# A change to a kernel

A Trainium2 kernel in raw Bass. Each change is traced through the code before it is run; then its result is given, and at the end why.

## The inputs

From the reference program:

~~~python
kernel_name = 'mk_conv_attn_hybrid_d4_conv_nchw512_r4_3b1ea1'
~~~

The reference program's inputs, by name, type and shape:

~~~text
x: float32 [256, 128, 7, 7]
L0_conv_gamma: float32 [128]
L0_conv_beta: float32 [128]
L0_conv_w_qkv: float32 [128, 384]
L0_conv_rel_table: float32 [13, 13, 8]
L0_conv_w_out: float32 [128, 128]
L0_conv_b_out: float32 [128]
L1_conv_gn_scale: float32 [128]
L1_conv_gn_bias: float32 [128]
L1_conv_wq: float32 [128, 128]
L1_conv_bq: float32 [128]
L1_conv_wk: float32 [128, 128]
L1_conv_bk: float32 [128]
L1_conv_wv: float32 [128, 128]
L1_conv_bv: float32 [128]
L1_conv_wp: float32 [128, 128]
L1_conv_bp: float32 [128]
L2_ffn_Wg: float32 [128, 8]
L2_ffn_bg: float32 [8]
L2_ffn_W1: float32 [8, 128, 192]
L2_ffn_b1: float32 [8, 192]
L2_ffn_W2: float32 [8, 192, 128]
L2_ffn_b2: float32 [8, 128]
L3_attn_Wq: float32 [128, 128]
L3_attn_bq: float32 [128]
L3_attn_Wk: float32 [128, 128]
L3_attn_bk: float32 [128]
L3_attn_Wv: float32 [128, 128]
L3_attn_bv: float32 [128]
L3_ffn_Wr: float32 [8, 128]
L3_ffn_br: float32 [8]
L3_ffn_W1: float32 [8, 128, 512]
L3_ffn_b1: float32 [8, 512]
L3_ffn_W2: float32 [8, 512, 128]
L3_ffn_b2: float32 [8, 128]
~~~

## The kernel

This version passes the check below. Parts that the changes do not touch are left out, as marked.

~~~python
from contextlib import ExitStack
import concourse.bass as bass
from concourse import mybir
F32 = mybir.dt.float32
F32R = mybir.dt.float32r
U32 = mybir.dt.uint32
I32 = mybir.dt.int32
BF16 = mybir.dt.bfloat16
ALU = mybir.AluOpType
ACT = mybir.ActivationFunctionType
AX_X = mybir.AxisListType.X
C = 128
# ... lines 13 to 28 left out
TOKENS = IMAGES * N
BLOCK = 512
# ... lines 31 to 33 left out
NBLK = (2 * TOKENS + EXPERTS * (BLOCK - 1)) // BLOCK
# ... lines 35 to 40 left out
def over_groups(eng, body, head=2, tail=2):
    for g in range(head):
        body(g, g % 2)
    with eng.Fori(head // 2, (NG - tail) // 2) as i:
# ... lines 45 to 95 left out
def heads_phase(nc, sh, kind, weights, x_in, later=()):
# ... lines 97 to 99 left out
    offs = [HEADS * sum(widths[:i]) for i in range(len(scales))]
    SW = HEADS * sum(widths)
# ... lines 102 to 109 left out
        sem = ctx.enter_context(PhaseSemaphores(nc, kind))
# ... lines 111 to 587 left out
def over_steps(eng, body, lead, lag=1, turn=4):
# ... lines 589 to 591 left out
    with eng.Fori(4 // turn, stop // turn) as i:
# ... lines 593 to 612 left out
        sem = ctx.enter_context(PhaseSemaphores(nc, kind))
# ... lines 614 to 977 left out
def scales_phase(nc, sh, weights):
# ... lines 979 to 984 left out
    with ExitStack() as ctx:
# ... lines 986 to 989 left out
        sem = ctx.enter_context(PhaseSemaphores(nc, "scales"))
# ... lines 991 to 1027 left out
        PR = [t for row in pr for t in row]
# ... lines 1029 to 1412 left out
                act.activation(dst, src, ACT.Copy).then_inc(v_left, 1)
            def body(s):
                for p in range(PAIRS):
                    if p == 0:
                        inverse(s.ahead(2))
                        k_out(s.ahead(1), (3,))
                    if p == 2:
                        o_out(s.ahead(-3))
                    expo(*pair(s, p, 1))
                    turned(*pair(s, p, -9))
                    if p == 0:
                        arrange(s.ahead(1))
                    if p == 1:
                        lowered(s.ahead(-1))
                        v_out(s.ahead(-1))
                    if p == 2:
                        q_out(s.ahead(2))
                        square(s.ahead(3))
                        k_out(s.ahead(2), (0,))
                    if p == 3:
                        k_out(s.ahead(2), (1, 2))
                        logvar(s.ahead(3))
            over_steps(act, body, LEAD, LATE)
class Experts:
    def __init__(self, hidden):
        self.hidden = hidden
        self.part = C if hidden % C == 0 else 96
        self.chunks = hidden // self.part
        self.half = hidden + self.chunks * C
        self.bias_at = 2 * self.half
        self.width = 2 * self.half + self.chunks + 1
MOE2, MOE3 = Experts(192), Experts(512)
def tiles_of(c):
    return range(c * CHUNK, min(TILES, (c + 1) * CHUNK))
def chunk_tiles():
    sizes = [4] * 24 + [2]
    starts = [sum(sizes[:i]) for i in range(len(sizes))]
# ... lines 1450 to 1455 stand in the diff
QUAD = 4
class Dispatch:
    NR = 3
    def __init__(self, nc, sh, sb, sem, kind, e, wsplit, rows_dram, xt, small):
        self.sh, self.e, self.wsplit, self.rows_dram, self.xt, self.small = sh, e, wsplit, rows_dram, xt, small
        self.wg, self.bg = (sh.wg2, sh.bg2) if kind == "d2" else (sh.wg3, sh.bg3)
        self.w_in, self.bias_in = (sh.inputs["L2_ffn_W"], sh.inputs["L2_ffn_b"]) if kind == "d2" else (sh.inputs["L3_ffn_W"], sh.inputs["L3_ffn_b"])
        self.wgc = sb("wgc", [C, EXPERTS])
        self.below, self.ones, self.base16 = sb("below", [C, C], BF16), sb("ones", [C, C], BF16), sb("base16", [C, EXPERTS], BF16)
        self.below_f, self.ones_f = sb("below_f", [C, C]), sb("ones_f", [C, C])
        self.base8, self.tokens = sb("base8", [C, EXPERTS]), sb("tokens", [C, TILES])
        self.upto8, self.steps, self.blocks = sb("upto8", [C, EXPERTS * EXPERTS]), sb("steps", [C, STEPS]), sb("blocks", [C, NBLK])
        self.pad = sb("pad", [C, BLOCK // C, ROW])
        self.raw = [sb(f"raw{i}", [C, e.half]) for i in range(2)]
        self.wh, self.wl = [sb(f"wh{i}", [C, e.half], F32R) for i in range(2)], [sb(f"wl{i}", [C, e.half]) for i in range(2)]
        self.st, self.mv = sb("dst", [C, QUAD, 6]), [sb(f"mv{i}", [C, QUAD, 2]) for i in range(2)]
        self.rs = [sb(f"drs{i}", [C, WIDE]) for i in range(2)]
        self.nm = [sb(f"nm{i}", [C, QUAD]) for i in range(2)]
        self.row = [sb(f"row{i}", [C, WIDE, ROW]) for i in range(self.NR)]
        self.lg = sb("lg", [C, WIDE, EXPERTS])
        self.top, self.idx = sb("top", [C, WIDE, 8]), sb("idx", [C, WIDE, 8], U32)
        self.idf = [sb(f"idf{i}", [C, WIDE, 2]) for i in range(2)]
        self.pick = [sb(f"pick{i}", [C, WIDE, 2, EXPERTS]) for i in range(2)]
        self.seen = [sb(f"seen{i}", [C, WIDE, EXPERTS], BF16) for i in range(2)]
        self.count = [sb(f"count{i}", [C, EXPERTS], BF16) for i in range(2)]
        self.more = sb("more", [C, EXPERTS])
        self.gap, self.ex, self.den = sb("gap", [C, WIDE]), sb("ex", [C, WIDE]), sb("den", [C, WIDE])
        self.at = sb("at", [C, WIDE, 2, EXPERTS])
        self.spot = sb("spot", [C, WIDE, 2])
        self.pos = [sb(f"pos{i}", [C, WIDE, 2], U32) for i in range(self.NR)]
        self.total, self.offs = sb("total", [C, EXPERTS]), sb("offs", [C, EXPERTS], I32)
        self.over, self.full = sb("over", [C, EXPERTS, STEPS]), sb("full", [C, EXPERTS])
        self.ends8, self.ends = sb("ends8", [C, EXPERTS, EXPERTS]), sb("ends", [C, EXPERTS])
        self.past, self.gone = sb("past", [C, NBLK, EXPERTS]), sb("gone", [C, NBLK, EXPERTS])
        self.begun, self.where = sb("begun", [C, NBLK]), sb("where", [C, NBLK])
        self.loaded, self.ready, self.centred = sem("loaded"), sem("ready"), sem("centred_gate")
        self.raw_loaded = [sem(f"raw_loaded{i}") for i in range(2)]
        self.high, self.low = sem("w_high"), sem("w_low")
        self.w_stored = [sem(f"w_stored{i}") for i in range(2)]
        self.b_stored = sem("b_stored")
        self.xt_mm, self.log_mm, self.stat, self.mean_var = sem("turned"), sem("logits"), sem("stats"), sem("mean_var")
        self.ln_done, self.rs_done, self.nm_done, self.normed = sem("logvar_d"), sem("rstd_d"), sem("negmean"), sem("normed_d")
        self.scaled, self.biased, self.top_done, self.idx_done = sem("scaled"), sem("biased"), sem("top"), sem("index")
        self.idf_done, self.pick_done, self.seen_done, self.more_done = sem("indexf"), sem("picked"), sem("seen"), sem("more")
        self.count_done, self.pos_mm = sem("counted"), sem("pos_mm")
# ... lines 1501 to 1510 stand in the diff
                         (self.upto8, "c_upto8"), (self.steps, "c_steps"), (self.blocks, "c_blocks")):
            sp.dma_start(dst[:, :], self.sh.inputs[src]).then_inc(self.loaded, 16)
        sp.dma_start(self.pad[:, :, :], self.sh.inputs["c_pad"]).then_inc(self.loaded, 16)
        sp.dma_start(wsplit[:, :, e.bias_at:e.width], self.bias_in).then_inc(self.b_stored, 16)
        for x in range(EXPERTS + 1):
            if x < EXPERTS:
                if x >= 2:
                    sp.wait_ge(self.low, x - 1)
                sp.dma_start(self.raw[x % 2][:, :], self.w_in[x]).then_inc(self.raw_loaded[x % 2], 16)
            if x >= 1:
                sp.wait_ge(self.low, x)
                sp.dma_start(wsplit[x - 1, :, 0:e.half], self.wh[(x - 1) % 2][:, :].bitcast(F32)).then_inc(self.w_stored[(x - 1) % 2], 16)
                sp.dma_start(wsplit[x - 1, :, e.half:2 * e.half], self.wl[(x - 1) % 2][:, :]).then_inc(self.w_stored[(x - 1) % 2], 16)
    def pads(self, sp):
        sp.wait_ge(self.loaded, 16 * 8)
        spare = self.rows_dram[EXPERTS * REGION:EXPERTS * REGION + BLOCK].rearrange("(t p) c -> p t c", p=C)
        sp.dma_start(spare, self.pad[:, :, :]).then_inc(self.padded, 16)
        sp.wait_ge(self.tab, 2)
        for x in range(EXPERTS):
            n = sp.value_load(self.offs[0:1, x:x + 1], min_val=0, max_val=EXPERTS * REGION - BLOCK)
            sp.dma_start(self.rows_dram[bass.ds(n, BLOCK)].rearrange("(t p) c -> p t c", p=C), self.pad[:, :, :]).then_inc(self.padded, 16)
        for j in range(2):
            sp.wait_ge(self.w_stored[j], 32 * EXPERTS // 2)
        sp.wait_ge(self.b_stored, 16)
        sp.wait_ge(self.padded, 16 * (EXPERTS + 1))
    def centre_gate(self, pe):
        pe.matmul(self.small[:, 0:EXPERTS], self.sh.centre_w[:, :], self.wg[:, :], start=True, stop=True).then_inc(self.centred, 1)
        pe.wait_ge(self.ready, 5)
    def turn(self, pe, q):
        c, t0, nt, o = QUADS[q]
        if q >= len(self.xt):
            pe.wait_ge(self.normed, q - len(self.xt) + 1)
        for i in range(nt):
            last = pe.transpose(self.xt[q % len(self.xt)][:, i * C:(i + 1) * C], self.sh.X[:, (t0 + i) * C:(t0 + i + 1) * C], self.sh.ident[:, :])
        last.then_inc(self.xt_mm, 1)
    def logits(self, pe, c, placed):
        t0, nt = CHUNKS[c]
# ... lines 1548 to 1557 left out
    def positions(self, pe, c, scaled):
        nt = CHUNKS[c][1]
        out = self.ranks(nt)
        flat = self.seen[c % 2][:, 0:nt, :].rearrange("p t e -> p (t e)")
        pe.wait_ge(self.scaled, scaled)
        if c >= 1:
            pe.wait_ge(self.at_done, c)
        pe.wait_ge(self.seen_done, c + 1)
        pe.wait_ge(self.count_done, c + 1)
        pe.matmul(out, self.below[:, :], flat, start=True, stop=False, skip_group_check=True)
        pe.matmul(out, self.ones[:, :], self.count[c % 2][:, :][:, None, :].to_broadcast([C, nt, EXPERTS]), start=False, stop=False,
                  skip_group_check=True)
        for d in range(1, nt):
            pe.matmul(out[:, d * EXPERTS:], self.ones[:, :], flat[:, 0:(nt - d) * EXPERTS], start=False, stop=False, skip_group_check=True)
        pe.matmul(out, self.ones[:, :], self.base16[:, :][:, None, :].to_broadcast([C, nt, EXPERTS]), start=False, stop=True,
                  skip_group_check=True).then_inc(self.pos_mm, 1)
    def totals(self, pe):
        n = len(CHUNKS)
        pe.wait_ge(self.count_done, n + 1)
        pe.wait_ge(self.at_done, n)
        pe.matmul(self.small[:, 0:EXPERTS], self.ones[:, :], self.count[n % 2][:, :], start=True, stop=True).then_inc(self.total_mm, 1)
    def split_high(self, act, x):
        act.wait_ge(self.raw_loaded[x % 2], 16 * (x // 2 + 1))
        if x >= 2:
            act.wait_ge(self.w_stored[x % 2], 32 * (x // 2))
        act.activation(self.wh[x % 2][:, :], self.raw[x % 2][:, :], ACT.Copy).then_inc(self.high, 1)
    def rstd(self, act, q):
        c, t0, nt, o = QUADS[q]
        rs = self.rs[c % 2][:, o:o + nt]
        act.wait_ge(self.mean_var, q + 1)
        if c >= 2:
            act.wait_ge(self.normed, LAST_QUAD[c - 2] + 1)
            act.wait_ge(self.scaled, c - 1)
            act.wait_ge(self.nm_done, LAST_QUAD[c - 2] + 1)
        act.activation(rs, self.mv[q % 2][:, 0:nt, 1], ACT.Ln, bias=self.sh.eps5[:, 0:1]).then_inc(self.ln_done, 1)
        act.wait_ge(self.ln_done, q + 1)
        act.activation(rs, rs, ACT.Exp, scale=-0.5).then_inc(self.rs_done, 1)
    def norm(self, act, q):
        c, t0, nt, o = QUADS[q]
        j = c % self.NR
# ... lines 1598 to 1604 stand in the diff
        last.then_inc(self.normed, 1)
    def gate(self, act, c):
        nt = CHUNKS[c][1]
        act.wait_ge(self.gap_done, c + 1)
        if c >= 1:
            act.wait_ge(self.den_done, c)
            act.wait_ge(self.col_done, c)
        act.activation(self.ex[:, 0:nt], self.gap[:, 0:nt], ACT.Exp).then_inc(self.ex_done, 1)
    def names(self, act, c):
        t0, nt = CHUNKS[c]
# ... lines 1615 to 1621 stand in the diff
    def prepare(self, dve):
        dve.memset(self.count[0][:, :], 0.0).then_inc(self.count_done, 1)
        dve.memset(self.base16[:, :], 0.0).then_inc(self.ready, 1)
        dve.wait_ge(self.loaded, 16 * 8)
        dve.wait_ge(self.ready, 1)
        dve.tensor_copy(self.base16[0:1, :], self.base8[0:1, :]).then_inc(self.ready, 1)
        dve.tensor_copy(self.below[:, :], self.below_f[:, :]).then_inc(self.ready, 1)
        dve.tensor_copy(self.ones[:, :], self.ones_f[:, :]).then_inc(self.ready, 1)
        dve.wait_ge(self.centred, 1)
        dve.tensor_copy(self.wgc[:, :], self.small[:, 0:EXPERTS]).then_inc(self.ready, 1)
    def split_low(self, dve, x):
        dve.wait_ge(self.high, x + 1)
        if x >= 2:
            dve.wait_ge(self.w_stored[x % 2], 32 * (x // 2))
        dve.tensor_tensor(self.wl[x % 2][:, :], self.raw[x % 2][:, :], self.wh[x % 2][:, :].bitcast(F32), ALU.subtract).then_inc(self.low, 1)
    def stats(self, dve, q):
        c, t0, nt, o = QUADS[q]
        xt = self.xt[q % len(self.xt)]
        dve.wait_ge(self.xt_mm, q + 1)
        if q >= 1:
            dve.wait_ge(self.mean_var, q)
        for i in range(nt):
            last = dve.bn_stats(self.st[:, i, :], xt[:, i * C:(i + 1) * C])
        last.then_inc(self.stat, 1)
        dve.wait_ge(self.stat, q + 1)
        if q >= 2:
            dve.wait_ge(self.ln_done, q - 1)
            dve.wait_ge(self.nm_done, q - 1)
        for i in range(nt):
            last = dve.bn_aggr(self.mv[q % 2][:, i, :], self.st[:, i, :])
        last.then_inc(self.mean_var, 1)
    def negmean(self, dve, q):
        c, t0, nt, o = QUADS[q]
        dve.wait_ge(self.rs_done, q + 1)
        if q >= 2:
            dve.wait_ge(self.normed, q - 1)
        dve.scalar_tensor_tensor(out=self.nm[q % 2][:, 0:nt], in0=self.mv[q % 2][:, 0:nt, 0], scalar=-1.0, in1=self.rs[c % 2][:, o:o + nt],
                                 op0=ALU.mult, op1=ALU.mult).then_inc(self.nm_done, 1)
    def scale(self, dve, c):
        nt = CHUNKS[c][1]
# ... lines 1662 to 1667 left out
    def choose(self, dve, c):
        nt, h = CHUNKS[c][1], c % 2
# ... lines 1670 to 1677 left out
            last = dve.max(top[:, i, :], lg[:, i, :])
        last.then_inc(self.top_done, 1)
        dve.wait_ge(self.top_done, c + 1)
        if c >= 1:
            dve.wait_ge(self.idf_done, c)
            dve.wait_ge(self.ex_done, c)
        dve.tensor_tensor(self.gap[:, 0:nt], top[:, 0:nt, 1], top[:, 0:nt, 0], ALU.subtract).then_inc(self.gap_done, 1)
        for i in range(nt):
            last = dve.max_index(idx[:, i, :], top[:, i, :], lg[:, i, :])
        last.then_inc(self.idx_done, 1)
        dve.wait_ge(self.idx_done, c + 1)
        if c >= 2:
            dve.wait_ge(self.named, 2 * c - 2)
        dve.tensor_copy(idf[:, 0:nt, :], idx[:, 0:nt, 0:2]).then_inc(self.idf_done, 1)
        dve.wait_ge(self.idf_done, c + 1)
        if c >= 2:
            dve.wait_ge(self.at_done, c - 1)
        dve.tensor_tensor(pick[:, 0:nt, :, :], self.sh.iota8[:, :][:, None, None, :].to_broadcast(pairs),
                          idf[:, 0:nt, :][:, :, :, None].to_broadcast(pairs), ALU.is_equal).then_inc(self.pick_done, 1)
        dve.wait_ge(self.pick_done, c + 1)
        if c >= 2:
            dve.wait_ge(self.pos_mm, c - 1)
            dve.wait_ge(self.more_done, c - 1)
        dve.tensor_tensor(seen[:, 0:nt, :], pick[:, 0:nt, 0, :], pick[:, 0:nt, 1, :], ALU.add).then_inc(self.seen_done, 1)
        dve.wait_ge(self.seen_done, c + 1)
        dve.wait_ge(self.count_done, c + 1)
        dve.tensor_reduce(self.more[:, :], seen[:, 0:nt, :].rearrange("p t e -> p e t"), AX_X, ALU.add).then_inc(self.more_done, 1)
        dve.wait_ge(self.more_done, c + 1)
        if c >= 1:
            dve.wait_ge(self.pos_mm, c)
        dve.tensor_tensor(self.count[1 - h][:, :], self.count[h][:, :], self.more[:, :], ALU.add).then_inc(self.count_done, 1)
    def weigh(self, dve, c):
        nt, j = CHUNKS[c][1], c % self.NR
        row = self.row[j]
        dve.wait_ge(self.ex_done, c + 1)
        if c >= 1:
            dve.wait_ge(self.g0_done, c)
# ... lines 1715 to 1721 stand in the diff
                                 op0=ALU.add, op1=ALU.mult).then_inc(self.col_done, 1)
    def place(self, dve, c):
        nt, j, h = CHUNKS[c][1], c % self.NR, c % 2
        dve.wait_ge(self.pos_mm, c + 1)
        if c >= 1:
            dve.wait_ge(self.spot_done, c)
        dve.tensor_tensor(self.at[:, 0:nt, :, :], self.pick[h][:, 0:nt, :, :],
                          self.ranks(nt).rearrange("p (t e) -> p t e", e=EXPERTS)[:, :, None, :].to_broadcast([C, nt, 2, EXPERTS]),
                          ALU.mult).then_inc(self.at_done, 1)
        dve.wait_ge(self.at_done, c + 1)
        if c >= 1:
# ... lines 1733 to 1739 stand in the diff
        sh, tab = self.sh, self.tab
        per_block = [C, NBLK, EXPERTS]
        total, full, ends, begun, where = self.total, self.full, self.ends, self.begun, self.where
        dve.wait_ge(self.total_mm, 1)
        dve.tensor_copy(total[:, :], self.small[:, 0:EXPERTS]).then_inc(tab, 1)
        dve.wait_ge(tab, 1)
        dve.tensor_tensor(self.offs[:, :], total[:, :], self.base8[:, :], ALU.add).then_inc(tab, 1)
        dve.tensor_tensor(self.over[:, :, :], total[:, :][:, :, None].to_broadcast([C, EXPERTS, STEPS]),
                          self.steps[:, :][:, None, :].to_broadcast([C, EXPERTS, STEPS]), ALU.is_gt).then_inc(tab, 1)
        dve.wait_ge(tab, 3)
        dve.tensor_reduce(full[:, :], self.over[:, :, :], AX_X, ALU.add).then_inc(tab, 1)
        dve.wait_ge(tab, 4)
        dve.tensor_tensor(self.ends8[:, :, :], self.upto8[:, :].rearrange("p (e f) -> p e f", f=EXPERTS),
                          full[:, :][:, None, :].to_broadcast([C, EXPERTS, EXPERTS]), ALU.mult).then_inc(tab, 1)
        dve.wait_ge(tab, 5)
        dve.tensor_reduce(ends[:, :], self.ends8[:, :, :], AX_X, ALU.add).then_inc(tab, 1)
        dve.wait_ge(tab, 6)
        dve.tensor_tensor(self.past[:, :, :], self.blocks[:, :][:, :, None].to_broadcast(per_block),
                          ends[:, :][:, None, :].to_broadcast(per_block), ALU.is_ge).then_inc(tab, 1)
        dve.wait_ge(tab, 7)
        dve.tensor_reduce(sh.blk_e[:, :], self.past[:, :, :], AX_X, ALU.add).then_inc(tab, 1)
        dve.tensor_tensor(self.gone[:, :, :], self.past[:, :, :], full[:, :][:, None, :].to_broadcast(per_block), ALU.mult).then_inc(tab, 1)
        dve.wait_ge(tab, 9)
        dve.tensor_reduce(begun[:, :], self.gone[:, :, :], AX_X, ALU.add).then_inc(tab, 1)
        dve.wait_ge(tab, 10)
        dve.tensor_tensor(begun[:, :], self.blocks[:, :], begun[:, :], ALU.subtract).then_inc(tab, 1)
        dve.tensor_scalar(where[:, :], sh.blk_e[:, :], float(REGION), None, ALU.mult).then_inc(tab, 1)
        dve.wait_ge(tab, 12)
        dve.scalar_tensor_tensor(out=where[:, :], in0=begun[:, :], scalar=float(BLOCK), in1=where[:, :], op0=ALU.mult,
                                 op1=ALU.add).then_inc(tab, 1)
        dve.wait_ge(tab, 13)
        dve.tensor_scalar(sh.blk_row[:, :], where[:, :], float(EXPERTS * REGION), None, ALU.min).then_inc(tab, 1)
        dve.tensor_scalar(sh.blk_w[:, :], sh.blk_e[:, :], float(EXPERTS - 1), None, ALU.min).then_inc(tab, 1)
        dve.wait_ge(tab, 15)
    def scatter(self, pool, c):
        nt, j = CHUNKS[c][1], c % self.NR
        pool.wait_ge(self.pos_done, c + 1)
        pool.wait_ge(self.normed, LAST_QUAD[c] + 1)
        pool.wait_ge(self.col_done, c + 1)
# ... lines 1779 to 1789 stand in the diff
        while groups_done(step) * T < (t0 + nt) * C:
            step += 1
        turns.append(step)
        step += 1
    return turns
def token_dispatch_phase(nc, sh, kind, e, wsplit, rows_dram):
    X, ident = sh.X, sh.ident
    LEAD = 4
    with ExitStack() as ctx:
        def sb(name, shape, dt=F32):
            return ctx.enter_context(nc.sbuf_tensor(f"{kind}_{name}", shape, dt))
        def ps(name, shape):
            return ctx.enter_context(nc.psum_tensor(f"{kind}_{name}", shape, F32))
        sem = ctx.enter_context(PhaseSemaphores(nc, kind))
        cps = [ps(f"cen{i}", [C, 512]) for i in range(2)]
        st, tps, sps, ops_ = ps("st", [C, 512]), ps("turn", [C, 512]), ps("sps", [C, 512]), ps("ops", [C, 512])
        d = Dispatch(nc, sh, sb, sem, kind, e, wsplit, rows_dram, [ps("xt", [C, 512])], ps("small", [C, 512]))
        sq, rs = sb("sq", [C, T]), sb("rs", [C, T])
        xn = [sb(f"xn{i}", [C, GI, B1]) for i in range(2)]
        vt = [sb(f"vt{i}", [R, 4, C]) for i in range(4)]
        sc = sb("sc", [R, PAIRS, N])
        pr = [sb(f"pr{i}", [R, PAIRS, B1]) for i in range(2)]
        mx, sm = sb("mx", [R, PAIRS]), sb("sm", [R, PAIRS])
        rc = [sb(f"rc{i}", [R, PAIRS]) for i in range(2)]
        pt = [sb(f"pt{i}", [C, 2, 2, 2, N]) for i in range(2)]
        zeroed = sem("zeroed")
        mean_done, sq_done, var_done, ln_done, rs_done, xn_done = (
            sem("mean"), sem("squared"), sem("variance"), sem("logvar"), sem("rstd"), sem("normed"))
        v_mm, v_done, s_mm, max_done, sub_done, exp_done = sem("v_mm"), sem("v_out"), sem("s_mm"), sem("maxed"), sem("shifted"), sem("exped")
        sum_done, rec_done, prob_done = sem("summed"), sem("recip"), sem("probs")
        t_mm, t_done, pv_mm, res_done = sem("t_mm"), sem("t_out"), sem("pv_mm"), sem("residual")
        turns = sorting_steps(lambda step: max(0, min(NG, step - 1)))
        last_step = turns[-1] + 3
        block = ctx.enter_context(nc.Block())
        def images(ap):
            return ap.rearrange("c (b n) -> c b n", n=N)
        def group(g):
            return 0 <= g < NG
# ... lines 1828 to 1836 left out
        def _(pe):
# ... lines 1838 to 1885 left out
            for s in range(-LEAD, last_step):
# ... lines 1887 to 1892 left out
                for c in chunks(s - 2):
                    d.positions(pe, c, len([k for k in range(len(CHUNKS)) if turns[LAST_QUAD[k]] <= s - 1]))
# ... lines 1895 to 1904 left out
                for c in chunks(s):
                    d.logits(pe, c, len([k for k in range(len(CHUNKS)) if turns[LAST_QUAD[k]] <= s - 2]))
# ... lines 1907 to 2029 left out
        def _(pool):
            for c in range(len(CHUNKS)):
                d.scatter(pool, c)
            d.all_sent(pool)
def dispatch_phase(nc, sh, kind, e, wsplit, rows_dram):
    with ExitStack() as ctx:
# ... lines 2036 to 2039 left out
        sem = ctx.enter_context(PhaseSemaphores(nc, kind))
# ... lines 2041 to 2062 left out
            d.totals(pe)
        @block.scalar
        def _(act):
            act.preload_act_table_set(EXP_SET)
            for s in range(last):
                for c in chunks(s - 2):
                    d.gate(act, c)
                    d.names(act, c)
                for q in quads(s - 1):
                    d.rstd(act, q)
                    d.norm(act, q)
                if 1 <= s <= EXPERTS:
                    d.split_high(act, s - 1)
        @block.vector
        def _(dve):
            d.prepare(dve)
            for s in range(last):
                for q in quads(s - 1):
                    d.negmean(dve, q)
                for c in chunks(s - 2):
                    d.weigh(dve, c)
                    d.place(dve, c)
                for c in chunks(s - 1):
                    d.scale(dve, c)
                    d.choose(dve, c)
                for q in quads(s):
                    d.stats(dve, q)
                if 1 <= s <= EXPERTS:
                    d.split_low(dve, s - 1)
            d.table(dve)
        @block.gpsimd
        def _(pool):
            for c in range(len(CHUNKS)):
                d.scatter(pool, c)
            d.all_sent(pool)
def blocks_phase(nc, sh, kind, e, func, wsplit, rows_dram, y_dram):
    ident = sh.ident
    K, P, H = e.chunks, e.part, e.hidden
    S = BLOCK // C
    LAG = 2
    NW, NX, NH, NY = 3, 3, 4, 3
    with ExitStack() as ctx:
        def sb(name, shape, dt=F32):
            return ctx.enter_context(nc.sbuf_tensor(f"{kind}_{name}", shape, dt))
        def ps(name, shape):
            return ctx.enter_context(nc.psum_tensor(f"{kind}_{name}", shape, F32))
        sem = ctx.enter_context(PhaseSemaphores(nc, kind))
        xps = ps("xps", [C, BLOCK])
        hps = [ps(f"hps{i}", [C, BLOCK]) for i in range(3)]
        yps = [ps(f"yps{i}", [C, BLOCK]) for i in range(2)]
        tps = [ps(f"tps{i}", [C, S, C]) for i in range(2)]
        w = [sb(f"w{i}", [C, e.width], F32R) for i in range(NW)]
        xb = [sb(f"xb{i}", [C, S, ROW]) for i in range(NX)]
        xh, xl = [sb(f"xh{i}", [C, BLOCK], F32R) for i in range(2)], [sb(f"xl{i}", [C, BLOCK], F32R) for i in range(2)]
        ah = [sb(f"ah{i}", [C, BLOCK]) for i in range(NH)]
        hh, hl = [sb(f"hh{i}", [C, BLOCK], F32R) for i in range(NH)], [sb(f"hl{i}", [C, BLOCK], F32R) for i in range(NH)]
        ys = [sb(f"ys{i}", [C, BLOCK]) for i in range(2)]
        yr = [sb(f"yr{i}", [C, S, C]) for i in range(NY)]
        second = sb("second", [C, S])
        gate = [sb(f"gate{i}", [C, S]) for i in range(NY)]
        to = [sb(f"to{i}", [C, S], U32) for i in range(NY)]
        w_loaded = [sem(f"w_loaded{i}") for i in range(NW)]
        x_loaded = [sem(f"x_loaded{i}") for i in range(NX)]
        x_mm, xh_done, xl_done = sem("x_turned"), sem("x_high"), sem("x_low")
# ... lines 2127 to 2133 stand in the diff
            return w[b % NW][:, e.bias_at + k:e.bias_at + k + 1].bitcast(F32)
        def high_on_act(n):
            return n % 2 == 1
        @block.sync
        def _(sp):
            for b in range(NBLK):
                if b >= NX:
                    sp.wait_ge(x_mm, b - NX + 1)
                    sp.wait_ge(gate_done, b - NX + 1)
                    sp.wait_ge(to_done, b - NX + 1)
                r = sp.value_load(sh.blk_row[0:1, b:b + 1], min_val=0, max_val=EXPERTS * REGION)
                sp.dma_start(xb[b % NX][:, :, :], rows_dram[bass.ds(r, BLOCK)].rearrange("(t p) c -> p t c", p=C)).then_inc(x_loaded[b % NX], 16)
                if b >= NW:
                    sp.wait_ge(y_done, b - NW + 1)
                x = sp.value_load(sh.blk_w[0:1, b:b + 1], min_val=0, max_val=EXPERTS - 1)
                sp.dma_start(w[b % NW][:, :].bitcast(F32), wsplit[bass.ds(x, 1)].rearrange("a p c -> p (a c)")).then_inc(w_loaded[b % NW], 16)
        @block.tensor
        def _(pe):
            def turn_x(b):
                if b >= NBLK:
                    return
                pe.wait_ge(x_loaded[b % NX], 16 * (b // NX + 1))
                if b >= 1:
                    pe.wait_ge(xl_done, b)
                for t in range(S):
                    last = pe.transpose(xps[:, t * C:(t + 1) * C], xb[b % NX][:, t, 0:C], ident[:, :])
                last.then_inc(x_mm, 1)
            def hidden(n):
                b, k = divmod(n, K)
                ww, j = w[b % NW], b % 2
                if k == 0:
                    pe.wait_ge(w_loaded[b % NW], 16 * (b // NW + 1))
                    pe.wait_ge(xl_done, b + 1)
                if n >= 3:
                    pe.wait_ge(h_done, n - 2)
                out = hps[n % 3][0:P, :]
                pe.matmul(out, ww[:, W1H + k * P:W1H + (k + 1) * P], xh[j][:, :], start=True, stop=False)
# ... lines 2171 to 2183 left out
            def turn_y(b):
# ... lines 2185 to 2187 left out
                for t in range(S):
# ... lines 2189 to 2191 left out
            for n in range(NBLK * K + LAG + 1):
                if n < NBLK * K:
# ... lines 2194 to 2198 left out
                if LAG <= n < NBLK * K + LAG:
                    output(n - LAG)
        @block.scalar
        def _(act):
            act.preload_act_table_set("gelu_and_others" if func == ACT.Gelu else "gelu_apprx_tanh_and_others")
            def high_x(b):
                if b >= NBLK:
# ... lines 2206 to 2218 left out
                    if n >= NH:
                        act.wait_ge(y_mm, n - NH + 1)
                    act.activation(hh[n % NH][0:P, :], ah[n % NH][0:P, :], ACT.Copy).then_inc(hh_act, 1)
            def out_y(b):
                act.wait_ge(y_mm, (b + 1) * K)
                if b >= 2:
                    act.wait_ge(t_mm, b - 1)
                act.activation(ys[b % 2][:, :], yps[b % 2][:, :], ACT.Identity, bias=bias(b, K)).then_inc(y_done, 1)
            high_x(0)
            for n in range(NBLK * K + LAG):
                if n < NBLK * K:
                    hide(n)
                    if n % K == K - 2:
                        high_x(n // K + 1)
                if n >= LAG and (n - LAG) % K == K - 1:
                    out_y((n - LAG) // K)
        @block.vector
        def _(dve):
            def low_x(b):
                if b >= NBLK:
                    return
                dve.wait_ge(xh_done, b + 1)
                if b >= 2:
                    dve.wait_ge(h_mm, (b - 1) * K)
                dve.tensor_tensor(xl[b % 2][:, :], xps[:, :], xh[b % 2][:, :].bitcast(F32), ALU.subtract).then_inc(xl_done, 1)
            def split(n):
                dve.wait_ge(h_done, n + 1)
                if n >= NH:
                    dve.wait_ge(y_mm, n - NH + 1)
                if high_on_act(n):
                    dve.wait_ge(hh_act, n // 2 + 1)
                else:
                    dve.tensor_copy(hh[n % NH][0:P, :], ah[n % NH][0:P, :]).then_inc(hh_dve, 1)
                    dve.wait_ge(hh_dve, n // 2 + 1)
                dve.tensor_tensor(hl[n % NH][0:P, :], ah[n % NH][0:P, :], hh[n % NH][0:P, :].bitcast(F32), ALU.subtract).then_inc(hl_done, 1)
            def address(b):
                j = b % NY
# ... lines 2256 to 2262 stand in the diff
                dve.tensor_scalar(second[:, :], rows[:, :, C + 1], sh.blk_e[:, b:b + 1], None, ALU.not_equal).then_inc(second_done, 1)
                dve.wait_ge(second_done, b + 1)
                dve.tensor_tensor(gate[j][:, :], second[:, :], rows[:, :, C + 3], ALU.mult).then_inc(gate_half, 1)
                dve.scalar_tensor_tensor(out=to[j][:, :], in0=second[:, :], scalar=float(TOKENS), in1=rows[:, :, C], op0=ALU.mult,
                                         op1=ALU.add).then_inc(to_done, 1)
                dve.wait_ge(gate_half, b + 1)
                dve.tensor_tensor(gate[j][:, :], rows[:, :, C + 2], gate[j][:, :], ALU.add).then_inc(gate_done, 1)
            def rows_y(b):
                j = b % NY
                dve.wait_ge(t_mm, b + 1)
                dve.wait_ge(gate_done, b + 1)
                dve.tensor_tensor(yr[j][:, :, :], tps[b % 2][:, :, :], gate[j][:, :][:, :, None].to_broadcast([C, S, C]),
                                  ALU.mult).then_inc(yr_done, 1)
            low_x(0)
            for n in range(NBLK * K + LAG + 1):
                if n < NBLK * K:
                    split(n)
                    if n % K == K - 2:
                        low_x(n // K + 1)
                    if n % K == K - 1:
                        address(n // K)
                if n >= LAG + 1 and (n - LAG - 1) % K == K - 1:
                    rows_y((n - LAG - 1) // K)
        @block.gpsimd
        def _(pool):
            for b in range(NBLK):
                j = b % NY
# ... lines 2290 to 2300 stand in the diff
    UNITS = [(f, n0) for f in range(2) for n0 in range(0, N, SPAN)]
    NB = 4
    with ExitStack() as ctx:
        def sb(name, shape, dt=F32):
            return ctx.enter_context(nc.sbuf_tensor(f"{kind}_{name}", shape, dt))
        sem = ctx.enter_context(PhaseSemaphores(nc, kind))
        zps = [ctx.enter_context(nc.psum_tensor(f"{kind}_zps{i}", [C, 8, C], F32)) for i in range(4)]
        yy = [sb(f"yy{i}", [HALF, 2, SPAN, C]) for i in range(NB)]
        z = [sb(f"z{i}", [HALF, SPAN, C]) for i in range(2)]
        y_loaded = [sem(f"y_loaded{i}") for i in range(NB)]
        added, turned, summed, preloaded = sem("added"), sem("turned"), sem("summed"), sem("preloaded")
        block = ctx.enter_context(nc.Block())
        @block.sync
        def _(sp):
            for u, (f, n0) in enumerate(UNITS):
                if u >= NB:
                    sp.wait_ge(added, u - NB + 1)
                for k in range(2):
                    r0 = k * TOKENS + f * HALF * N
                    src = y_dram[r0:r0 + HALF * N].rearrange("(b n) c -> b n c", n=N)
                    sp.dma_start(yy[u % NB][:, k], src[:, n0:n0 + SPAN]).then_inc(y_loaded[u % NB], 16)
            for dst, src in loads:
                sp.dma_start(dst, src).then_inc(preloaded, 16)
            sp.wait_ge(preloaded, 16 * len(loads))
        @block.gpsimd
        def _(pool):
            for u in range(len(UNITS)):
                pool.wait_ge(y_loaded[u % NB], 32 * (u // NB + 1))
                if u >= 2:
                    pool.wait_ge(turned, u - 1)
                pool.tensor_tensor(z[u % 2][:, :, :], yy[u % NB][:, 0], yy[u % NB][:, 1], ALU.add).then_inc(added, 1)
        @block.tensor
        def _(pe):
            for u in range(len(UNITS)):
                pe.wait_ge(added, u + 1)
                if u >= 4:
                    pe.wait_ge(summed, u - 3)
                for i in range(SPAN):
# ... lines 2339 to 2355 left out
        sem = ctx.enter_context(PhaseSemaphores(nc, "final"))
# ... lines 2357 to 2401 left out
def build(nc, a, out):
# ... lines 2403 to 2408 left out
    with ExitStack() as ctx:
# ... lines 2410 to 2419 left out
        sh.blk_e, sh.blk_row, sh.blk_w = sb("blk_e", [C, NBLK]), sb("blk_row", [C, NBLK], I32), sb("blk_w", [C, NBLK], I32)
# ... lines 2421 to 2441 left out
def constants():
# ... lines 2443 to 2456 left out
    one["c_blocks"] = np.tile(np.arange(NBLK, dtype=f), (C, 1))
# ... lines 2458 to 2501 left out
~~~

## The check

Each version is built for the chip and then run in the instruction-level simulator with its race detector on. The run must end, and the outputs must be finite and agree with the reference within bounds. A version can fail by a data race, a semaphore race, a deadlock, NaN or inf, wrong values, a read of memory that it has not written, or a refusal by the build. The simulator fills memory that was never written with NaN and refuses most reads of bytes that still belong to an earlier tile.

## Change 1, to the kernel above

~~~diff
--- before.py
+++ after.py
@@ -1450,6 +1450,7 @@
     assert starts[-1] + sizes[-1] == TILES
     return list(zip(starts, sizes))
 CHUNKS = chunk_tiles()
+IN_FLIGHT = 3
 QUADS = [(c, t0 + o, min(4, n - o), o) for c, (t0, n) in enumerate(CHUNKS) for o in range(0, n, 4)]
 LAST_QUAD = [max(q for q, quad in enumerate(QUADS) if quad[0] == c) for c in range(len(CHUNKS))]
 WIDE = max(n for _, n in CHUNKS)
@@ -1501,10 +1502,12 @@
         self.gap_done, self.ex_done, self.den_done, self.g0_done = sem("gap"), sem("exped_d"), sem("den"), sem("g0")
         self.col_done, self.named = sem("columns"), sem("named")
         self.at_done, self.spot_done, self.pos_done = sem("at"), sem("spots"), sem("positions")
-        self.scattered = [sem(f"scattered{i}") for i in range(self.NR)]
+        self.scattered = [sem(f"scattered{i}") for i in range(IN_FLIGHT)]
         self.total_mm, self.tab, self.padded = sem("total_mm"), sem("table"), sem("padded")
-    def scatters(self, c):
-        return sum(2 * CHUNKS[i][1] for i in range(c % self.NR, c + 1, self.NR))
+    def chunk_scattered(self, eng, c):
+        issued = sum(2 * CHUNKS[i][1] for i in range(c + 1))
+        for lane in range(IN_FLIGHT):
+            eng.wait_ge(self.scattered[lane], 16 * len(range(lane, issued, IN_FLIGHT)))
     def weights(self, sp):
         e, wsplit = self.e, self.wsplit
         for dst, src in ((self.below_f, "c_below"), (self.ones_f, "c_ones"), (self.base8, "c_base8"), (self.tokens, "c_tokens"),
@@ -1598,7 +1601,7 @@
         act.wait_ge(self.nm_done, q + 1)
         act.wait_ge(self.rs_done, q + 1)
         if c >= self.NR:
-            act.wait_ge(self.scattered[j], 16 * self.scatters(c - self.NR))
+            self.chunk_scattered(act, c - self.NR)
         for i in range(nt):
             last = act.activation(self.row[j][:, o + i, 0:C], self.xt[q % len(self.xt)][:, i * C:(i + 1) * C], ACT.Identity,
                                   bias=self.nm[q % 2][:, i:i + 1], scale=self.rs[c % 2][:, o + i:o + i + 1])
@@ -1615,7 +1618,7 @@
         j = c % self.NR
         act.wait_ge(self.loaded, 16 * 8)
         if c >= self.NR:
-            act.wait_ge(self.scattered[j], 16 * self.scatters(c - self.NR))
+            self.chunk_scattered(act, c - self.NR)
         act.activation(self.row[j][:, 0:nt, C], self.tokens[:, t0:t0 + nt], ACT.Copy).then_inc(self.named, 1)
         act.wait_ge(self.idf_done, c + 1)
         act.activation(self.row[j][:, 0:nt, C + 1], self.idf[c % 2][:, 0:nt, 0], ACT.Copy).then_inc(self.named, 1)
@@ -1715,7 +1718,7 @@
         dve.tensor_scalar(self.den[:, 0:nt], self.ex[:, 0:nt], 1.0, None, ALU.add).then_inc(self.den_done, 1)
         dve.wait_ge(self.den_done, c + 1)
         if c >= self.NR:
-            dve.wait_ge(self.scattered[j], 16 * self.scatters(c - self.NR))
+            self.chunk_scattered(dve, c - self.NR)
         dve.reciprocal(row[:, 0:nt, C + 2], self.den[:, 0:nt]).then_inc(self.g0_done, 1)
         dve.wait_ge(self.g0_done, c + 1)
         dve.scalar_tensor_tensor(out=row[:, 0:nt, C + 3], in0=self.ex[:, 0:nt], scalar=-1.0, in1=row[:, 0:nt, C + 2],
@@ -1733,7 +1736,7 @@
             dve.wait_ge(self.pos_done, c)
         dve.tensor_reduce(self.spot[:, 0:nt, :], self.at[:, 0:nt, :, :], AX_X, ALU.add).then_inc(self.spot_done, 1)
         if c >= self.NR:
-            dve.wait_ge(self.scattered[j], 16 * self.scatters(c - self.NR))
+            self.chunk_scattered(dve, c - self.NR)
         dve.wait_ge(self.spot_done, c + 1)
         dve.tensor_copy(self.pos[j][:, 0:nt, :], self.spot[:, 0:nt, :]).then_inc(self.pos_done, 1)
     def table(self, dve):
@@ -1779,11 +1782,13 @@
         pool.wait_ge(self.named, 2 * c + 2)
         for i in range(nt):
             for k in range(2):
+                n = sum(2 * CHUNKS[a][1] for a in range(c)) + 2 * i + k
+                if n >= IN_FLIGHT:
+                    pool.wait_ge(self.scattered[n % IN_FLIGHT], 16 * (n // IN_FLIGHT))
                 pool.indirect_dma_start(out=self.rows_dram, out_offset=bass.IndirectOffsetOnAxis(ap=self.pos[j][:, i, k:k + 1], axis=0),
-                                        in_=self.row[j][:, i, :], in_offset=None).then_inc(self.scattered[j], 16)
+                                        in_=self.row[j][:, i, :], in_offset=None).then_inc(self.scattered[n % IN_FLIGHT], 16)
     def all_sent(self, eng):
-        for j in range(self.NR):
-            eng.wait_ge(self.scattered[j], 16 * self.scatters(max(c for c in range(len(CHUNKS)) if c % self.NR == j)))
+        self.chunk_scattered(eng, len(CHUNKS) - 1)
 def sorting_steps(groups_done):
     turns, step = [], 0
     for c, t0, nt, o in QUADS:
@@ -2127,7 +2132,7 @@
         h_mm, h_done, hh_act, hh_dve, hl_done = sem("hidden_mm"), sem("hidden"), sem("h_high_act"), sem("h_high_dve"), sem("h_low")
         y_mm, y_done, t_mm, yr_done = sem("y_mm"), sem("y_out"), sem("y_turned"), sem("y_rows")
         second_done, gate_half, gate_done, to_done = sem("second"), sem("gate_half"), sem("gate"), sem("to")
-        sent = [sem(f"sent{i}") for i in range(NY)]
+        sent = [sem(f"sent{i}") for i in range(IN_FLIGHT)]
         block = ctx.enter_context(nc.Block())
         W1H, W1L, W2H, W2L = 0, e.half, H, e.half + H
         def bias(b, k):
@@ -2256,7 +2261,8 @@
                 rows = xb[b % NX]
                 dve.wait_ge(x_loaded[b % NX], 16 * (b // NX + 1))
                 if b >= NY:
-                    dve.wait_ge(sent[j], 16 * S * (b // NY))
+                    for lane in range(IN_FLIGHT):
+                        dve.wait_ge(sent[lane], 16 * len(range(lane, S * (b - NY + 1), IN_FLIGHT)))
                 if b >= 1:
                     dve.wait_ge(gate_half, b)
                     dve.wait_ge(to_done, b)
@@ -2290,11 +2296,14 @@
                 pool.wait_ge(yr_done, b + 1)
                 pool.wait_ge(to_done, b + 1)
                 for t in range(S):
+                    n = S * b + t
+                    if n >= IN_FLIGHT:
+                        pool.wait_ge(sent[n % IN_FLIGHT], 16 * (n // IN_FLIGHT))
                     pool.indirect_dma_start(out=y_dram, out_offset=bass.IndirectOffsetOnAxis(ap=to[j][:, t:t + 1], axis=0),
                                             in_=yr[j][:, t, :], in_offset=None, bounds_check=2 * TOKENS - 1,
-                                            oob_is_err=False).then_inc(sent[j], 16)
-            for j in range(NY):
-                pool.wait_ge(sent[j], 16 * S * len(range(j, NBLK, NY)))
+                                            oob_is_err=False).then_inc(sent[n % IN_FLIGHT], 16)
+            for lane in range(IN_FLIGHT):
+                pool.wait_ge(sent[lane], 16 * len(range(lane, S * NBLK, IN_FLIGHT)))
 def combine_phase(nc, sh, kind, y_dram, loads):
     X, ident = sh.X, sh.ident
     HALF, SPAN = IMAGES // 2, 7
~~~

### Trace

1. Hunks in order.
   - A constant `IN_FLIGHT = 3` is added after `CHUNKS`.
   - `Dispatch.scattered` becomes one semaphore per lane. `scatters` is replaced by `chunk_scattered`, which waits on three lanes.
   - The waits in `norm`, `names`, `weigh` and `place` switch to it; they guard `row[j]` and `pos[j]`.
   - `scatter` numbers each DMA `n`, waits on lane `n % 3` before issue and increments that lane.
   - `all_sent` waits for the last chunk.
   - In `blocks_phase`, `sent` becomes per lane. `address` waits on three lanes, the Pool loop gains a wait before each DMA, and the final wait is recounted.

2. Names and semaphore counts. `IN_FLIGHT` stands at module level before `class Dispatch`, so every use finds it. `NR = 3` and `NY = 3`, so each list keeps three semaphores and the names `scattered{i}` and `sent{i}` remain. All printed callers of `scatters` are replaced. The new `n` in `scatter` does not overwrite `nt`, `j`, `i` or `k`; in `blocks_phase` the Pool loop uses only `b`, `j` and `t` beside it. No SBUF or PSUM size moves.

3. Numbering in `scatter`. `CHUNKS` holds 24 chunks of 4 tiles and one of 2.
   - c=0: n = 0..7. c=1: n = 8..15. c=12: the base is 12*8 = 96, so n = 96..103.
   - c=24: the base is 192, with nt=2, so n = 192..195. In total 196 DMAs, with no gap and no repeat.
   - `chunk_scattered(c)` computes issued = 8, 16, 104 and 196 for the same chunks. Each is one above the chunk's last n, so the two counts agree.

4. Lane wait before issue. Is the threshold exactly the earlier work of the lane? For n=3 the wait is `scattered[0] >= 16`, which is DMA 0. For n=7 it is lane 1 at 32, being DMAs 1 and 4. For n=100 it is lane 1 at 16*33 = 528, being DMAs 1, 4, ..., 97, which are 33. For n=195 it is lane 0 at 16*65 = 1040, being DMAs 0..192 in threes, 65 of them. So one DMA at most is in flight per lane. The Trainium skill's DMA page warns that two DMAs in flight on one semaphore can fill each other's count; here the later one is not issued until the earlier full 16 has arrived, so no mixed sum can meet a threshold.

5. Consumer waits. Could act or dve be released by a DMA of a later chunk? For c=3, the wait is for chunk 0 with issued=8: lane 0 `len(range(0,8,3))` = 3 gives 48, lane 1 is 3 gives 48, lane 2 is 2 gives 32. DMAs 0,3,6 / 1,4,7 / 2,5 are the whole chunk. DMA 8 on lane 2 starts only after Pool sees 32, so the value 32 can come only from DMAs 2 and 5. For c=24 the wait is for chunk 21, issued=176: 59, 59, 58, giving 944, 944, 928. DMA 175 is n%3=1, the 59th on lane 1; DMA 174 is the 59th on lane 0; DMA 173 is the 58th on lane 2. The set is complete.

6. Coverage against the slot reuse. Chunk c reuses slot `c % 3`, last read by chunk c-3. The old wait named the DMAs of that slot up to c-3; the new one names all DMAs of chunks 0..c-3, a superset. `norm` still waits before its first activation into `row[j]`, `names` before column C, and `weigh` before the reciprocal into C+2, with the write to C+3 behind it on `g0_done`. `place` waits before `tensor_copy` into `pos[j]`. Every writer remains guarded.

7. Does the superset create a cycle? Dve in `place(3)` needs chunk 0 sent. Pool's `scatter(0)` needs `pos_done` 1, `normed` for quad 0, `col_done` 1 and `named` 2, none of which waits for chunk 3. The added Pool waits need only the completion of DMAs that Pool itself issued earlier (n-3). A DMA has no semaphore to wait for after issue. For chunk c in general, chunks 0..c-3 need producer work of those chunks, and Pool issues them in order, so even the old wait on c-3 required Pool to have passed all earlier ones. No edge points forward.

8. `all_sent`. `chunk_scattered(eng, 24)` waits for issued=196: lane 0 66 gives 1056, lanes 1 and 2 are 65 gives 1040. The sum 66+65+65 = 196 equals the DMAs issued, so nothing is still reading `row` or incrementing when Pool ends. The old maximum was 16*72 = 1152 for slot 1 or 2, so values do not grow.

9. Order at DRAM. `pads` waits for `tab >= 2`, unchanged, and the scatters still go to `rows_dram`. Extra waits delay scatters but remove no ordering: every removed wait has a stronger counterpart by step 6. No new DRAM access or address appears.

10. `blocks_phase` Pool side. NBLK = (2*12544 + 8*511)//512 = 56 if TOKENS is the 98 tiles of 128 and EXPERTS is 8 (their lines are left out); the formulas hold for any count. S=4, so b=0 gives n 0..3, b=1 gives 4..7, b=55 gives 220..223. For n=3 the wait is lane 0 at 16; for n=223 lane 1 at 16*74, whose earlier DMAs 1..220 are 74. Final waits: 75, 75, 74, summing to 224.

11. `address(b)`. At b=3, `S * (b - NY + 1)` is 4: lanes 2, 1, 1, giving 32, 16, 16, exactly block 0, the last reader of `gate`-paired `to[0]` and `yr[0]`. At b=30 the count is 112: 38, 37, 37. At b=55 it is 212: 71, 71, 70. No threshold is zero. `rows_y(b)` follows `address(b)` through `gate_done`, so `yr[j]` is covered by the same wait.

12. Does dve block itself here? With K=2 `rows_y(b-3)` runs at n = 2(b-3)+1+3 = 2b-2, and `address(b)` at 2b+1. With K=4 they fall at 4b-6 and 4b+3. The `yr_done` that Pool needs for block b-3 is issued before the wait in both cases.

13. Weighing. The riskiest new point is the sharing of one lane by DMAs of neighbouring chunks, where a consumer could be freed early; `pool.wait_ge(self.scattered[n % IN_FLIGHT], 16 * (n // IN_FLIGHT))` closes it, and its `sent` twin does likewise. Counts match at both ends and no cycle was found. The forecast is that the version passes.

Verdict before the run: it passes the check (chance of passing: 95 in 100).

### Result

The version passed the check. It also gave the right result on a Trainium2 chip.

## Why change 1 passed

A near version failed with a semaphore race:

~~~text
SemaphoreRace: Pool (I-9705) waits for semaphore $137 d2_scattered0 >= 16, which can be met by Pool (I-9696) (incremented it to 16) and also by Pool (I-9702) (incremented it to 48): on hardware the wait may pass after either.
~~~

From that version to this one (the hunks that bear on the fault; 8 others are left out):

~~~diff
--- before.py
+++ after.py
@@ -1503,8 +1503,10 @@
         self.col_done, self.named = sem("columns"), sem("named")
         self.at_done, self.spot_done, self.pos_done = sem("at"), sem("spots"), sem("positions")
-        self.scattered = [sem(f"scattered{i}") for i in range(self.NR)]
+        self.scattered = [sem(f"scattered{i}") for i in range(IN_FLIGHT)]
         self.total_mm, self.tab, self.padded = sem("total_mm"), sem("table"), sem("padded")
-    def scatters(self, c):
-        return sum(2 * CHUNKS[i][1] for i in range(c % self.NR, c + 1, self.NR))
+    def chunk_scattered(self, eng, c):
+        issued = sum(2 * CHUNKS[i][1] for i in range(c + 1))
+        for lane in range(IN_FLIGHT):
+            eng.wait_ge(self.scattered[lane], 16 * len(range(lane, issued, IN_FLIGHT)))
     def weights(self, sp):
         e, wsplit = self.e, self.wsplit
@@ -1781,19 +1783,11 @@
         for i in range(nt):
             for k in range(2):
-                self.few_in_flight(pool, c, 2 * i + k)
+                n = sum(2 * CHUNKS[a][1] for a in range(c)) + 2 * i + k
+                if n >= IN_FLIGHT:
+                    pool.wait_ge(self.scattered[n % IN_FLIGHT], 16 * (n // IN_FLIGHT))
                 pool.indirect_dma_start(out=self.rows_dram, out_offset=bass.IndirectOffsetOnAxis(ap=self.pos[j][:, i, k:k + 1], axis=0),
-                                        in_=self.row[j][:, i, :], in_offset=None).then_inc(self.scattered[j], 16)
-    def few_in_flight(self, pool, c, n):
-        landed = n - (self.IN_FLIGHT - 1)
-        if landed > 0:
-            slot, upto = c % self.NR, (self.scatters(c - self.NR) if c >= self.NR else 0) + landed
-        elif c >= 1:
-            slot, upto = (c - 1) % self.NR, self.scatters(c - 1) + landed
-        else:
-            return
-        pool.wait_ge(self.scattered[slot], 16 * upto)
+                                        in_=self.row[j][:, i, :], in_offset=None).then_inc(self.scattered[n % IN_FLIGHT], 16)
     def all_sent(self, eng):
-        for j in range(self.NR):
-            eng.wait_ge(self.scattered[j], 16 * self.scatters(max(c for c in range(len(CHUNKS)) if c % self.NR == j)))
+        self.chunk_scattered(eng, len(CHUNKS) - 1)
 def sorting_steps(groups_done):
     turns, step = [], 0
@@ -2140,5 +2133,5 @@
         y_mm, y_done, t_mm, yr_done = sem("y_mm"), sem("y_out"), sem("y_turned"), sem("y_rows")
         second_done, gate_half, gate_done, to_done = sem("second"), sem("gate_half"), sem("gate"), sem("to")
-        sent = [sem(f"sent{i}") for i in range(NY)]
+        sent = [sem(f"sent{i}") for i in range(IN_FLIGHT)]
         block = ctx.enter_context(nc.Block())
         W1H, W1L, W2H, W2L = 0, e.half, H, e.half + H
@@ -2303,13 +2297,12 @@
                 pool.wait_ge(to_done, b + 1)
                 for t in range(S):
-                    if t >= IN_FLIGHT:
-                        pool.wait_ge(sent[j], 16 * (S * (b // NY) + t - IN_FLIGHT + 1))
-                    elif b >= 1:
-                        pool.wait_ge(sent[(b - 1) % NY], 16 * (S * ((b - 1) // NY) + S + t - IN_FLIGHT + 1))
+                    n = S * b + t
+                    if n >= IN_FLIGHT:
+                        pool.wait_ge(sent[n % IN_FLIGHT], 16 * (n // IN_FLIGHT))
                     pool.indirect_dma_start(out=y_dram, out_offset=bass.IndirectOffsetOnAxis(ap=to[j][:, t:t + 1], axis=0),
                                             in_=yr[j][:, t, :], in_offset=None, bounds_check=2 * TOKENS - 1,
-                                            oob_is_err=False).then_inc(sent[j], 16)
-            for j in range(NY):
-                pool.wait_ge(sent[j], 16 * S * len(range(j, NBLK, NY)))
+                                            oob_is_err=False).then_inc(sent[n % IN_FLIGHT], 16)
+            for lane in range(IN_FLIGHT):
+                pool.wait_ge(sent[lane], 16 * len(range(lane, S * NBLK, IN_FLIGHT)))
 def combine_phase(nc, sh, kind, y_dram, loads):
     X, ident = sh.X, sh.ident
~~~

The risk lies in several indirect DMAs on one semaphore. The near version waited per DMA but let every DMA of a chunk increment `self.scattered[j]`. Before the fourth DMA of chunk 0, `few_in_flight` has `landed` = 1 and waits for `scattered[0] >= 16`. DMAs 0, 1 and 2 are then all in flight on that semaphore, which can reach 48. The message says exactly this: the wait can be met by the increment to 16 and also by the one to 48. The two incrementing instructions are likely DMA 0 and DMA 2.

Here `.then_inc(self.scattered[n % IN_FLIGHT], 16)` gives each DMA in flight its own lane. The line `pool.wait_ge(self.scattered[n % IN_FLIGHT], 16 * (n // IN_FLIGHT))` holds back the next DMA on a lane until all earlier ones there have landed. DMA 3 waits for lane 0 at 16, which only DMA 0 can supply; DMA 6 waits for 32, after DMA 3.

The deciding rule comes from the message: a wait must not be satisfiable by an increment that it does not count and that is ordered neither after the wait nor after the increments it counts. The Trainium skill's DMA page gives the chip's side: two DMAs in flight on one semaphore can fill each other's count, so each slot in flight needs its own.

`chunk_scattered` keeps the readers right: after chunk 0 it asks for 48, 48 and 32, all eight DMAs. The `sent` lanes follow the same scheme.

The trace in hindsight. The forecast was right. Step 4 decided it, with step 5 for the readers in other engines: one DMA at most is in flight per lane.

Step 8 is false in "The old maximum was 16*72 = 1152 for slot 1 or 2". Slot 0 held chunks 0, 3, ..., 24, which is 8*8 + 4 = 68 DMAs, or 1088; slots 1 and 2 held 64 each, or 1024. The new maximum in that phase is 1056, so the step's conclusion still stands for the maximum, though not for every value: slots 1 and 2 held 1024, and lanes 1 and 2 reach 1040.

Step 10 took TOKENS and EXPERTS from lines left out, and said so; its lane formulas do not depend on them. The pass agrees with steps 7 and 12, which found no cycle.

To carry over. When a kernel throttles DMAs in flight by waiting on their completion semaphore, check that each increment of a wait's semaphore that the wait does not count is ordered after the wait or after the increments it counts. When completion counts move from slots to lanes, recount every reader's threshold over all lanes.
